# A change to a kernel

A Trainium2 kernel in raw Bass. Each change is traced through the code before it is run; then its result is given, and at the end why.

## The inputs

From the reference program:

~~~python
kernel_name = 'mk_adj_preln_d1_adj_r2_326f29'
_drawn_inputs = setup_inputs
def setup_inputs(seed: int=0):
    np.random.seed(seed)
    _w = jnp.asarray
    def _rec_inputs():
        import jax
        import jax.numpy as jnp
        _gk = jax.random.key(seed)
        x = -0.0006058 + 1.001 * jax.random.normal(jax.random.fold_in(_gk, 1), (4096, 128), jnp.float32)
        _w = (1.0 + jnp.arange(4096, dtype=jnp.float32)) ** (-0.5)
        _w = _w / _w.mean()
        _pij = jnp.clip(0.00390625 * _w[:, None] * _w[None, :], 0.0, 1.0)
        _a = jax.random.uniform(jax.random.fold_in(_gk, 2), (4096, 4096)) < _pij
        adj = _a.astype(jnp.int32)
        return (x, adj)
    x, adj = _rec_inputs()
    def _L0_gnn_setup():
        import jax, jax.numpy as jnp
        import numpy as np
        N, F = (4000, 128)
        NEG_SLOPE = 0.2
        key = jax.random.key(seed)
        k1, k2, k3, k4, k5, k6, k7 = jax.random.split(key, 7)
        node_embeddings = jax.random.normal(k1, (N, F), dtype=jnp.float32)
        adj_matrix = jax.random.randint(k2, (N, N), 0, 2, dtype=jnp.int32)
        s = 1.0 / np.sqrt(F)
        W_w = jax.random.uniform(k3, (F, F), dtype=jnp.float32, minval=-s, maxval=s)
        W_b = jax.random.uniform(k4, (F,), dtype=jnp.float32, minval=-s, maxval=s)
        s2 = 1.0 / np.sqrt(2 * F)
        a_src = jax.random.uniform(k5, (F,), dtype=jnp.float32, minval=-s2, maxval=s2)
        a_dst = jax.random.uniform(k6, (F,), dtype=jnp.float32, minval=-s2, maxval=s2)
        a_b = jax.random.uniform(k7, (), dtype=jnp.float32, minval=-s2, maxval=s2)
        return {'node_embeddings': node_embeddings, 'adj_matrix': adj_matrix, 'W_w': W_w, 'W_b': W_b, 'a_src': a_src, 'a_dst': a_dst, 'a_b': a_b}
    _L0_gnn_all = _L0_gnn_setup()
    _L0_gnn_in = {k: v for k, v in _L0_gnn_all.items() if k in ('W_w', 'W_b', 'a_src', 'a_dst', 'a_b')}
    del _L0_gnn_all
    return {'x': x, 'adj': adj, 'L0_gnn_W_w': _L0_gnn_in['W_w'], 'L0_gnn_W_b': _L0_gnn_in['W_b'], 'L0_gnn_a_src': _L0_gnn_in['a_src'], 'L0_gnn_a_dst': _L0_gnn_in['a_dst'], 'L0_gnn_a_b': _L0_gnn_in['a_b']}
def setup_inputs(seed=0):
    import zlib
    import numpy as np
    out = dict(_drawn_inputs(seed))
    spreads = {}
    factors = {'L0_gnn_a_src': 8.0, 'L0_gnn_a_dst': 5.812}
    for name, (base, spread) in spreads.items():
        noise = np.random.default_rng([zlib.crc32(name.encode()), seed]).standard_normal(out[name].shape)
        drawn = base * np.exp(spread * noise) if base else spread * noise
        out[name] = jnp.asarray(drawn.astype(out[name].dtype))
    for name, factor in factors.items():
        out[name] = (out[name] * factor).astype(out[name].dtype)
    return out
~~~

## The kernel

This version passes the check below. Parts that the changes do not touch are left out, as marked.

~~~python
from contextlib import ExitStack
import concourse.bass as bass
from concourse import mybir
def graph_attention_kernel(nc, x, adj, weights, out):
    f32, f16, f8 = mybir.dt.float32, mybir.dt.float16, mybir.dt.float8e4
    i32, u32 = mybir.dt.int32, mybir.dt.uint32
    ALU = mybir.AluOpType
    ACT = mybir.ActivationFunctionType
    AX = mybir.AxisListType
    N, F = x.shape
    P = 128
    Q, C, B, K = 4, 8, 32, 4
    TILES = N // P
    EPS, SLOPE = 1e-5, 0.2
    ONE = 2.0 ** 14
    H_NORM = float(F) ** 0.5 * 1.001
    MASKED = -3e38
    SPREAD = 10.0
    H_LIMIT = 1e15
    PAD = F + 1
    S, T_ = PAD, PAD + 1
    GLOB = 5
    SMALL = F + 4 + P + GLOB
    ONE8 = 56.0
    EDGE = 0x38383838
    HG = 3
    H_GROUPS = -(-TILES // HG)
    POOL_XN = (2, 4, 5, 7)
    DVE_HALVES = (3,)
    ACT_HALVES = {0: 2, 3: 4, 5: 5, 7: 6}
    LATE_S = 3
    WARM, WARM_AGAIN = 20, 9
    RING = 4
    FILL = 16 * Q
    QUADRANTS = (0, 2, 1, 3)
    SP_PART, POOL_PART = (0, 1), (2, 3)
    FIRST = 8 + RING
    LEAD = RING - 1
    ACT_SIGNS = (1, 2)
    DIVIDE = 6
    EVICT = 9
    AHEAD = 16 + DIVIDE + RING
    FULL = C - -(-AHEAD // 8)
    ADDED, STORED = AHEAD + 2, AHEAD + 3
    x_v = x.rearrange("(q c b k) f -> q b c (k f)", q=Q, c=C, b=B, k=K)
    adj_q = adj.rearrange("(h i c a k) (q j) -> c k h q a i j", h=2, i=2, c=C, a=B, k=K, q=Q)
    adj_rows = adj.rearrange("(q c b k) j -> c k q b j", q=Q, c=C, b=B, k=K)
    out_q = out.rearrange("(q c b k) f -> c q b (k f)", q=Q, c=C, b=B, k=K)
    out_rows = out.rearrange("(q c b k) f -> c k q b f", q=Q, c=C, b=B, k=K)
    ctx = ExitStack()
    with ctx:
        def sb(name, shape, dt=f32):
            return ctx.enter_context(nc.sbuf_tensor(name, shape, dt))
        def sem(name):
            return ctx.enter_context(nc.semaphore(name))
        x_sb = sb("x_sb", [P, TILES, F])
        xn = sb("xn", [P, TILES, F])
        AT = sb("AT", [P, 2, C, 512], u32)
        hT = AT[:, 1].bitcast(f32).rearrange("p c i -> p (c i)")
        raw = sb("raw", [P, RING, 2, 1024], i32)
        adj8 = sb("adj8", [P, RING, 2048], f8)
        lo_mask = sb("lo_mask", [P, RING, 512], u32)
        hi_mask = sb("hi_mask", [P, RING, 512], u32)
        BD = sb("BD", [P, TILES, 2, 2, PAD], f16)
        nt_col = sb("nt_col", [P, TILES])
        BD_col = sb("BD_col", [P, 2, TILES])
        AC_col = sb("AC_col", [P, 2, TILES])
        red = sb("red", [P, 3])
        top3 = sb("top3", [3, 1])
        glob_w = sb("glob_w", [3, GLOB])
        glob = sb("glob", [P, GLOB])
# ... lines 72 to 76 left out
        H = sb("H", [P, TILES, F + 3])
# ... lines 78 to 99 left out
        s_bc = sb("s_bc", [P, N])
        flag = sb("flag", [P, 4], i32)
        t_bc = s_bc
        g_adj = raw[:, 0:2].rearrange("p r s j -> p (r s j)")
        g_pen = AT[:, 0].bitcast(f32).rearrange("p c i -> p (c i)")
        g_e = xn.rearrange("p t f -> p (t f)")
        g_pt = lo_mask[:, 0:2].bitcast(f32).rearrange("p r (k i) -> p r k i", k=K)
# ... lines 107 to 109 left out
        ps = ctx.enter_context(nc.psum_tensor("ps", [P, 8, 512], f32))
# ... lines 111 to 145 left out
        tables_hi_ready = sem("tables_hi_ready")
        raw_in = [sem(f"raw_in{i}") for i in range(RING)]
        raw_by_pool = [sem(f"raw_by_pool{i}") for i in range(RING)]
        raw_converted = sem("raw_converted")
        halves_turned = sem("halves_turned")
        act_signs = sem("act_signs")
        dve_signs = sem("dve_signs")
        lo_masks = sem("lo_masks")
        masks_ready = sem("masks_ready")
        steps_used = sem("steps_used")
        group_done = sem("group_done")
# ... lines 157 to 171 left out
        g_out_stored = sem("g_out_stored")
        def converted(h):
            of_dve = len([i for i in DVE_HALVES if i <= h])
            return (dve_converted, of_dve) if h in DVE_HALVES else (raw_converted, h + 1 - of_dve)
        block = ctx.enter_context(nc.Block())
        @block.sync
        def _(sp):
            sp.dma_start(small[:], weights[:, :]).then_inc(small_in, 16)
            for i in range(4):
                for q in QUADRANTS:
                    sp.dma_start(x_sb[B * q:B * q + B, 2 * K * i:2 * K * i + 2 * K, :]
                                 .rearrange("p (c k) f -> p c (k f)", k=K),
                                 x_v[q, :, 2 * i:2 * i + 2, :]).then_inc(x_in[i], 16)
            def load(h, c, k, pair, part):
                for q in part:
                    sp.dma_start(raw[B * q:B * q + B, h % RING], adj_q[c, k, pair, q]).then_inc(raw_in[h % RING], 16)
            for h in range(FIRST):
                if h >= RING:
                    sp.wait_ge(*converted(h - RING))
                load(h, h // 8, h % 8 // 2, h % 2, QUADRANTS)
            sp.wait_ge(flag_ready, 1)
            fast = sp.value_load(flag[0:1, 0:1], min_val=0, max_val=1)
            with sp.If(fast == 1):
                sp.sem_inc(res_stored, 64)
                def store(m):
                    sp.wait_ge(res_ready, 4 * m + (K + 4))
                    for q in QUADRANTS:
                        sp.dma_start(out_q[m, q], res[B * q:B * q + B].rearrange("p k f -> p (k f)")
                                     ).then_inc(res_stored, 16)
                def loads(m, r0, r1):
                    for r in range(r0, r1):
                        sp.wait_ge(raw_converted, 8 * m + (r - RING))
                        load(r, m + r // 8, r % 8 // 2, r % 2, SP_PART)
                loads(0, FIRST, STORED)
                with sp.Fori(0, FULL) as m:
                    store(m)
                    loads(m, STORED, STORED + 8)
                store(FULL)
                loads(FULL, STORED, 8 * (C - FULL))
                for m in range(FULL + 1, C):
                    store(m)
                sp.wait_ge(res_stored, 64 + 64 * C)
            with sp.Else():
                for i in range(RING):
                    sp.wait_ge(raw_in[i], FILL * 3)
                sp.sem_inc(g_out_stored, 16)
                with sp.Fori(0, C) as c:
                    for k in range(K):
                        t = c * K + k
                        sp.wait_ge(g_adj_free, t + 1)
                        sp.dma_start(g_adj[:], adj_rows[c, k]).then_inc(g_adj_in, 16)
                        sp.wait_ge(g_out_ready, t + 2)
                        sp.dma_start(out_rows[c, k], g_out).then_inc(g_out_stored, 16)
                sp.wait_ge(g_out_stored, 16 * TILES + 16)
        @block.scalar
        def _(act):
# ... lines 228 to 230 left out
            nc.scalar.activation(vec[:, 1:2], vec[:, 0:1], ACT.Sqrt).then_inc(ssq_ready, 1)
            def convert(h):
                act.wait_ge(raw_in[h % RING], h // RING * FILL + FILL)
                if h >= RING:
                    act.wait_ge(halves_turned, h - RING + 1)
                nc.scalar.activation(adj8[:, h % RING, :], raw[:, h % RING].rearrange("p s j -> p (s j)"),
                                     ACT.Sign, saturate=False).then_inc(raw_converted, 1)
            convert(0)
            act.wait_ge(var_ready, 1)
            nc.scalar.activation(rstd[:], var[:], ACT.Sqrt).then_inc(std_ready, 1)
            nc.scalar.activation(vec[:, 7:8], vec[:, 0:1], ACT.Exp, scale=0.0)
            convert(1)
            def spread_s(g):
                act.wait_ge(sbc_in_psum, g + 1)
                nc.scalar.activation(s_bc[:, 512 * g:512 * g + 512], ps[:, 5 + g % 2, :], ACT.Identity,
                                     bias=bias_row[:, F:F + 1]).then_inc(sbc_ready, 1)
            for g in range(8):
# ... lines 248 to 250 left out
                    act.wait_ge(weights_ready, 2)
                if 1 <= g <= LATE_S:
                    spread_s(g - 1)
                if g in ACT_HALVES:
                    convert(ACT_HALVES[g])
            def signs_of(c, r, ss, count):
                signs = lo_mask[:, r % RING].bitcast(mybir.dt.int8).rearrange("p (i k) -> p k i", k=K)
                for k in range(count):
                    last = nc.scalar.activation(signs[:, k], s_bc[:, bass.ds(ss * 512, 512)], ACT.Sign,
                                                bias=H[:, K * c + k, T_:T_ + 1])
                last.then_inc(act_signs, 1)
            convert(7)
            spread_s(3)
            act.wait_ge(glob_ready, 1)
            nc.scalar.activation(BD_col[:, 0], t_col, ACT.Exp, bias=glob[:, 0:1])
            nc.scalar.activation(BD_col[:, 1], t_col, ACT.Exp, bias=glob[:, 1:2], scale=SLOPE).then_inc(BD_ready, 1)
            act.wait_ge(AC_logs, 1)
            nc.scalar.activation(AC_col[:], AC_col[:], ACT.Exp).then_inc(AC_ready, 1)
            def tables_hi(c):
                for t in range(K * c, K * c + K):
                    for part in range(2):
                        last = nc.scalar.activation(BD[:, t, part, 0, :], H[:, t, 0:PAD], ACT.Copy,
                                                    scale=BD_col[:, part, t:t + 1])
                last.then_inc(tables_hi_ready, 1)
            act.wait_ge(H_ready, H_GROUPS)
            act.wait_ge(BD_ready, 1)
            tables_hi(0)
            spread_s(4)
            spread_s(5)
            act.wait_ge(H_ready, -(-K * LEAD // HG))
            act.wait_ge(sbc_ready, 1)
            signs_of(0, 0, 0, ACT_SIGNS[0])
            spread_s(6)
            spread_s(7)
            act.wait_ge(flag_ready, 1)
            fast = act.value_load(flag[0:1, 0:1], min_val=0, max_val=1)
            with act.If(fast == 1):
                def bytes_of(m, r, first=False):
                    if r < RING and first:
                        act.wait_ge(raw_in[r % RING], 3 * FILL)
                    else:
                        act.wait_ge(raw_in[r % RING], m * FILL + (FILL // 2 * (r // RING) + 3 * FILL))
                        act.wait_ge(raw_by_pool[r % RING], m * FILL + FILL // 2 * (r // RING))
                    act.wait_ge(halves_turned, 8 * m + (r + 5))
                    act.sem_inc(act_gate, 1)
                    nc.scalar.activation(adj8[:, r % RING, :], raw[:, r % RING].rearrange("p s j -> p (s j)"),
                                         ACT.Sign, saturate=False).then_inc(raw_converted, 1)
                def evict(m):
                    for k in range(K):
                        if k < K - 1:
                            act.wait_ge(group_done, 3 * m + (k + 1))
                        else:
                            act.wait_ge(steps_used, 8 * m + (8 + RING))
                        if k == 0:
                            act.wait_ge(sums_read, m + 1)
                        act.sem_inc(act_gate, 1)
                        nc.scalar.activation(ga[:, k, :], ps[:, k, 0:2 * PAD], ACT.Copy,
                                             scale=AC_col[:, 0, bass.ds(4 * m + k, 1)]).then_inc(ga_ready, 1)
                def step(m, r, build=False, turn=True, lag=0):
                    if turn and r != EVICT:
                        bytes_of(m, r - lag, first=build and r - lag < RING)
                    act.wait_ge(steps_used, 8 * m + (r + 1))
                    act.sem_inc(act_gate, 1)
                    signs_of(r % 8, r, m + r // 8, ACT_SIGNS[r % 2])
                    if build and r < 7:
                        tables_hi(r + 1)
                    if r == EVICT:
                        evict(m)
                        if turn:
                            bytes_of(m, r - lag)
                act.wait_ge(AC_ready, 1)
                tables_hi(1)
                signs_of(1, 1, 0, ACT_SIGNS[1])
                bytes_of(0, 0, first=True)
                signs_of(2, 2, 0, ACT_SIGNS[0])
                tables_hi(2)
                bytes_of(0, 1, first=True)
                tables_hi(3)
                for r in range(LEAD, 8):
                    step(0, r, build=True, lag=1)
                act.wait_ge(sbc_ready, 8)
                step(0, 8, lag=1)
                step(0, 9, lag=1)
                bytes_of(0, 9)
                step(0, 10)
                with act.Fori(1, C - 2) as m:
                    for r in range(LEAD, LEAD + 8):
                        step(m, r)
                for r in range(LEAD, LEAD + 8):
                    step(C - 2, r, turn=r < 8)
                for r in range(LEAD, 8):
                    step(C - 1, r, turn=False)
                evict(C - 1)
            with act.Else():
                for g in range(8):
                    act.wait_ge(tbc_in_psum, g + 1)
                    nc.scalar.activation(t_bc[:, 512 * g:512 * g + 512], ps[:, 4 + g % 2, :], ACT.Identity,
                                         bias=bias_row[:, F + 1:F + 2]).then_inc(tbc_ready, 1)
                with act.Fori(0, TILES) as t:
                    act.wait_ge(g_e_ready, t + 1)
                    nc.scalar.activation(g_e[:, :], g_e[:, :], ACT.Exp, bias=g_max[:, 1:2]).then_inc(g_p_ready, 1)
# ... lines 352 to 354 left out
                            act.wait_ge(g_pt_used, t * 8 + (g + 7))
                        nc.scalar.copy(g_pt[:, g % 2], ps[:, g % 2, :].rearrange("p (a b) -> p a b", a=4)
                                       ).then_inc(g_pT_ready, 1)
        @block.vector
        def _(dve):
            order = [0]
            def link(ins):
                order[0] += 1
                ins.then_inc(dve_order, 1)
                dve.wait_ge(dve_order, order[0])
            V = nc.vector
            at_v = AT[:].rearrange("p x c (k q a) -> p x k q c a", k=K, q=Q)
            def turn(parity, r):
                for i in range(2):
                    last = V.transpose(at_v[:, parity, r // 2, 2 * (r % 2) + i],
                                       adj8[:, r % RING, 1024 * i:1024 * i + 1024].bitcast(u32)
                                       .rearrange("p (c b) -> p c b", c=C))
                last.then_inc(halves_turned, 1)
            V.memset(ones[:], 1.0)
            V.memset(red[:], 0.0)
            V.memset(H[:, :, 0:1], ONE)
            def statistics(t):
                if t % 8 == 0:
                    dve.wait_ge(x_in[t // 8], 64)
                return V.bn_stats(stats[:, t, :], x_sb[:, t, :])
            def link_past(t, ins):
                order[0] += 1
                ins.then_inc(dve_order, 1)
                statistics(t)
                dve.wait_ge(dve_order, order[0])
# ... lines 385 to 392 left out
            link_past(10, V.tensor_scalar(red[:, 2:3], vec[:, 3:4], 1e-15, 1e37, ALU.max, ALU.min))
            link_past(11, V.tensor_scalar(vec[:, 4:5].bitcast(i32), red[:, 2:3].bitcast(i32), 0x7F800000, None,
                                          ALU.bitwise_and))
            link_past(12, V.reciprocal(vec[:, 5:6], vec[:, 4:5]))
# ... lines 397 to 402 left out
            for t in range(15, TILES):
                last = statistics(t)
            link(last)
            V.tensor_tensor(var[:], stats[:, :, 2], stats[:, :, 5], ALU.add)
            V.tensor_tensor(mean[:], stats[:, :, 1], stats[:, :, 4], ALU.add)
# ... lines 408 to 423 left out
            def take_H(i):
                dve.wait_ge(H_in_psum, i + 1)
                n = min(HG, TILES - HG * i)
                V.tensor_tensor(H[:, HG * i:HG * i + n, 1:F + 3],
                                ps[:, 2 + i % 3, 0:n * (F + 2)].rearrange("p (a f) -> p a f", a=n),
                                bias_row[:].unsqueeze(1).to_broadcast([P, n, F + 2]), ALU.add).then_inc(H_ready, 1)
            def convert(h):
                dve.wait_ge(raw_in[h % RING], h // RING * FILL + FILL)
                if h >= RING:
                    dve.wait_ge(halves_turned, h - RING + 1)
                V.tensor_scalar(adj8[:, h % RING, :].bitcast(mybir.dt.uint8),
                                raw[:, h % RING].rearrange("p s j -> p (s j)"),
                                0.0, ONE8, ALU.not_equal, ALU.mult).then_inc(dve_converted, 1)
            def normalise(g):
                for t in range(4 * g, 4 * g + 4):
                    last = V.tensor_scalar(xn[:, t, :], x_sb[:, t, :], mean[:, t:t + 1], rstd[:, t:t + 1],
                                           ALU.subtract, ALU.mult)
                last.then_inc(xn_ready, 1)
            taken = 0
            for g in range(10):
# ... lines 444 to 451 left out
                if g == 2:
                    normalise(6)
                while taken < H_GROUPS and (min(HG * taken + HG, TILES) <= 4 * (g - 1) or g == 9):
                    take_H(taken)
                    taken += 1
                if 1 <= g < 6:
                    if g - 1 in DVE_HALVES:
                        convert(g - 1)
                    dve.wait_ge(*converted(g - 1))
                    turn(0, g - 1)
            dve.wait_ge(H_ready, H_GROUPS)
            V.tensor_reduce(red[:, 0:1], t_col, AX.X, ALU.max)
            link(V.tensor_scalar(nt_col[:], t_col, -1.0, None, ALU.mult))
            V.tensor_reduce(red[:, 1:2], nt_col[:], AX.X, ALU.max).then_inc(red_ready, 1)
            def signs_of(c, r, ss, ks):
                signs = lo_mask[:, r % RING].bitcast(mybir.dt.uint8).rearrange("p (i k) -> p k i", k=K)
                for k in ks:
                    last = V.tensor_scalar(signs[:, k], s_bc[:, bass.ds(ss * 512, 512)],
                                           nt_col[:, K * c + k:K * c + k + 1], ONE8, ALU.is_lt, ALU.mult)
                return last
            def masks_of(r, n, adjT):
                dve.wait_ge(dve_signs, n)
                dve.wait_ge(act_signs, n)
                V.scalar_tensor_tensor(out=lo_mask[:, r % RING], in0=adjT, scalar=EDGE, in1=lo_mask[:, r % RING],
                                       op0=ALU.bitwise_and, op1=ALU.bitwise_and).then_inc(lo_masks, 1)
                dve.wait_ge(lo_masks, n)
                V.scalar_tensor_tensor(out=hi_mask[:, r % RING], in0=adjT, scalar=EDGE, in1=lo_mask[:, r % RING],
                                       op0=ALU.bitwise_and, op1=ALU.bitwise_xor).then_inc(masks_ready, 1)
            dve.wait_ge(*converted(5))
            turn(0, 5)
            dve.wait_ge(red_in_psum, 1)
            link(V.tensor_reduce(top3[:], ps[0:3, 7, 0:P], AX.X, ALU.max))
            V.tensor_scalar(glob_w[:], glob_from, top3[:], None, ALU.mult).then_inc(glob_w_ready, 1)
            dve.wait_ge(*converted(6))
            turn(0, 6)
            dve.wait_ge(glob_in_psum, 1)
            V.tensor_copy(glob[:], ps[:, 7, 0:GLOB]).then_inc(glob_ready, 1)
            dve.wait_ge(glob_ready, 1)
            V.tensor_scalar(tmp[:], s_col, 0.8, glob[:, 4:5], ALU.mult, ALU.add)
            link(V.tensor_scalar(vec[:, 8:9], glob[:, 3:4], H_LIMIT, None, ALU.is_le))
            V.tensor_scalar(AC_col[:, 0], tmp[:], 0.0, None, ALU.min)
            V.tensor_scalar(AC_col[:, 1], tmp[:], -1.0, 0.0, ALU.mult, ALU.min).then_inc(AC_logs, 1)
            V.scalar_tensor_tensor(out=flag[:, 0:1], in0=glob[:, 2:3], scalar=SPREAD, in1=vec[:, 8:9],
                                   op0=ALU.is_le, op1=ALU.mult).then_inc(flag_ready, 1)
            signs_of(0, 0, 0, (1, 2, 3)).then_inc(dve_signs, 1)
            dve.wait_ge(*converted(7))
            turn(0, 7)
            dve.wait_ge(halves_turned, 8)
            masks_of(0, 1, AT[:, 0, 0, :])
            dve.wait_ge(flag_ready, 1)
            fast = dve.value_load(flag[0:1, 0:1], min_val=0, max_val=1)
            with dve.If(fast == 1):
                dve.sem_inc(banks_free, 4)
                dve.sem_inc(sums_read, 1)
                def tables_lo(c):
                    dve.wait_ge(BD_ready, 1)
                    dve.wait_ge(tables_hi_ready, c + 1)
                    for t in range(K * c, K * c + K):
                        for part in range(2):
                            last = V.scalar_tensor_tensor(out=BD[:, t, part, 1, :], in0=H[:, t, 0:PAD],
                                                          scalar=BD_col[:, part, t:t + 1], in1=BD[:, t, part, 0, :],
                                                          op0=ALU.mult, op1=ALU.subtract)
                    last.then_inc(D_ready, 1)
                def turn_next(m, parity, r):
                    if r == 8:
                        dve.wait_ge(masks_ready, 8 * m + 8)
                    dve.wait_ge(raw_converted, 8 * m + (r + 8))
                    turn((parity + r // 8 + 1) % 2, r % 8)
                def evict(m):
                    for k in range(K):
                        dve.wait_ge(ga_ready, 4 * m + (k + 1))
                        V.scalar_tensor_tensor(out=acc[:, k, :], in0=ps[:, 4 + k, 0:2 * PAD],
                                               scalar=AC_col[:, 1, bass.ds(4 * m + k, 1)], in1=ga[:, k, :],
                                               op0=ALU.mult, op1=ALU.add).then_inc(banks_free, 1)
                def step(m, parity, r, build=False, turned=True, lag=0):
                    c, ss = r % 8, m + r // 8
                    dve.wait_ge(steps_used, 8 * m + (r + 1))
                    signs_of(c, r, ss, range(ACT_SIGNS[c % 2], K)).then_inc(dve_signs, 1)
                    if turned and r != EVICT:
                        turn_next(m, parity, r - lag)
                    if build:
                        tables_lo(c)
                        dve.wait_ge(D_ready, c + 1)
                    if c == 0:
                        dve.wait_ge(halves_turned, 8 * ss + 8)
                    if r == EVICT:
                        evict(m)
                    masks_of(r, 8 * m + (r + 1), AT[:, (parity + r // 8) % 2, c, :])
                    if turned and r == EVICT:
                        turn_next(m, parity, r - lag)
                def divide(m):
                    dve.wait_ge(banks_free, 4 * m + 8)
                    V.tensor_tensor(tot[:, :, 0:PAD], acc[:, :, 0:PAD], acc[:, :, PAD:2 * PAD],
                                    ALU.add).then_inc(sums_read, 1)
                    dve.wait_ge(sums_read, m + 2)
                    V.reciprocal(tot[:, :, PAD], tot[:, :, 0]).then_inc(divisors_ready, 1)
                    dve.wait_ge(divisors_ready, m + 1)
                    dve.wait_ge(res_ready, 4 * m + 4)
                    for k in range(K):
                        V.scalar_tensor_tensor(out=attn[:, k, :], in0=tot[:, k, 1:PAD],
                                               scalar=tot[:, k, PAD:PAD + 1], in1=e_bc[:],
                                               op0=ALU.mult, op1=ALU.mult).then_inc(attn_ready, 1)
                def finish(m):
                    dve.wait_ge(res_ready, 4 * m + 4)
                    def scale(k):
                        dve.wait_ge(divisors_ready, m + k + 1)
                        V.scalar_tensor_tensor(out=attn[:, k, :], in0=tot[:, k, 1:PAD],
                                               scalar=tot[:, k, PAD:PAD + 1], in1=e_bc[:],
                                               op0=ALU.mult, op1=ALU.mult).then_inc(attn_ready, 1)
                    for k in range(K):
                        dve.wait_ge(ga_ready, 4 * m + (k + 1))
                        V.scalar_tensor_tensor(out=acc[:, k, :], in0=ps[:, 4 + k, 0:2 * PAD],
                                               scalar=AC_col[:, 1, 4 * m + k:4 * m + k + 1],
                                               in1=ga[:, k, :], op0=ALU.mult, op1=ALU.add).then_inc(banks_free, 1)
                        if k:
                            scale(k - 1)
                        dve.wait_ge(banks_free, 4 * m + (k + 5))
                        V.tensor_tensor(tot[:, k, 0:PAD], acc[:, k, 0:PAD], acc[:, k, PAD:2 * PAD],
                                        ALU.add).then_inc(sums_read, 1)
                        dve.wait_ge(sums_read, m + (k + 2))
                        V.reciprocal(tot[:, k, PAD:PAD + 1], tot[:, k, 0:1]).then_inc(divisors_ready, 1)
                    scale(K - 1)
                dve.wait_ge(AC_ready, 1)
                tables_lo(0)
                step(0, 0, 1, build=True, turned=False)
                turn_next(0, 0, 0)
                step(0, 0, 2, build=True, turned=False)
                turn_next(0, 0, 1)
                for r in range(LEAD, 8):
                    step(0, 0, r, build=True, lag=1)
                dve.wait_ge(sbc_ready, 8)
                step(0, 0, 8, lag=1)
                step(0, 0, 9, lag=1)
                turn_next(0, 0, 9)
                step(0, 0, 10)
                with dve.Fori(0, (C - 4) // 2) as pair:
                    for odd in (1, 0):
                        m = 2 * pair + (2 - odd)
                        for r in range(LEAD, LEAD + 8):
                            if r == DIVIDE:
                                divide(2 * pair + (1 - odd))
                            step(m, odd, r)
                for m in (C - 3, C - 2):
                    for r in range(LEAD, LEAD + 8):
                        if r == DIVIDE:
                            divide(m - 1)
                        step(m, m % 2, r, turned=m < C - 2 or r < 8)
                for r in range(LEAD, 8):
                    if r == DIVIDE:
                        divide(C - 2)
                    step(C - 1, 1, r, turned=False)
                finish(C - 1)
            with dve.Else():
                dve.wait_ge(halves_turned, 8)
                dve.wait_ge(tables_hi_ready, 1)
                V.tensor_scalar(w_dst_bc[:], ones[:], w_aug[:, F + 1:F + 2], None, ALU.mult).then_inc(w_dst_ready, 1)
                dve.wait_ge(tbc_ready, 8)
                pen_v = g_pen[:].rearrange("p (c k q b) -> p q c b k", c=C, k=K, q=Q)
                adj_v = g_adj[:].rearrange("p (q c b k) -> p q c b k", q=Q, c=C, b=B)
                base = order[0]
                LINKS = 6
                dve.sem_inc(g_adj_free, 1)
                dve.sem_inc(g_out_ready, 1)
                with dve.Fori(0, TILES) as t:
                    step = [0]
                    def glink(ins):
                        step[0] += 1
                        ins.then_inc(dve_order, 1)
                        dve.wait_ge(dve_order, t * LINKS + (base + step[0]))
                    dve.wait_ge(g_adj_in, t * 16 + 16)
                    for q in range(Q):
                        last = V.tensor_scalar(pen_v[:, q], adj_v[:, q], 0.0, MASKED, ALU.is_equal, ALU.mult)
                    last.then_inc(g_adj_free, 1)
                    dve.wait_ge(g_pt_used, t * 8 + 8)
                    glink(V.tensor_scalar(g_e[:, :], t_bc[:], H[:, bass.ds(t, 1), S], None, ALU.add))
# ... lines 627 to 639 left out
        def _(pool):
            def normalise(g):
                at = slice(4 * g, 4 * g + 4)
                nc.gpsimd.tensor_tensor(xn[:, at, :], x_sb[:, at, :], mean[:, at].unsqueeze(2).to_broadcast([P, 4, F]),
                                        ALU.subtract).then_inc(pool_order, 1)
                pool.wait_ge(pool_order, POOL_XN.index(g) + 1)
                nc.gpsimd.tensor_tensor(xn[:, at, :], xn[:, at, :], rstd[:, at].unsqueeze(2).to_broadcast([P, 4, F]),
                                        ALU.mult).then_inc(pool_xn_ready, 1)
            pool.wait_ge(rstd_ready, 1)
            for g in POOL_XN:
                normalise(g)
            pool.wait_ge(flag_ready, 1)
            fast = pool.value_load(flag[0:1, 0:1], min_val=0, max_val=1)
            with pool.If(fast == 1):
                def loads(m, r0, r1):
                    for r in range(r0, r1):
                        pool.wait_ge(raw_converted, 8 * m + (r - RING))
                        for q in POOL_PART:
                            pool.dma_start(raw[B * q:B * q + B, r % RING],
                                           adj_q[m + r // 8, r % 8 // 2, r % 2, q]).then_inc(raw_by_pool[r % RING], 16)
                def residual(m):
                    pool.wait_ge(res_stored, m * 64 + 64)
                    for k in range(K):
                        pool.wait_ge(attn_ready, 4 * m + (k + 1))
                        nc.gpsimd.tensor_tensor(res[:, k, :], attn[:, k, :],
                                                x_sb[:, bass.ds(4 * m + k, 1), :].rearrange("p o f -> p (o f)"),
                                                ALU.add).then_inc(res_ready, 1)
                pool.sem_inc(res_ready, 4)
                loads(0, FIRST, ADDED)
                with pool.Fori(0, FULL) as m:
                    residual(m)
                    loads(m, ADDED, ADDED + 8)
                residual(FULL)
                loads(FULL, ADDED, 8 * (C - FULL))
                for m in range(FULL + 1, C):
                    residual(m)
        @block.tensor
        def _(pe):
            T = nc.tensor
# ... lines 679 to 688 left out
            def spread_s(g):
                if g >= 2:
                    pe.wait_ge(sbc_ready, g - 1)
                T.matmul(ps[:, 5 + g % 2, :], w_src_bc[:], hT[:, 512 * g:512 * g + 512],
                         start=True, stop=True).then_inc(sbc_in_psum, 1)
            for g in range(9):
                if g < 8:
# ... lines 696 to 701 left out
                    for a in range(4):
                        last = T.transpose(ps[:, g % 2, P * a:P * a + P], xn[:, 4 * g + a, :], ident)
                    last.then_inc(xnT_in_psum, 1)
                if g >= 1:
                    if g == 1:
# ... lines 707 to 710 left out
                    for t in range(4 * g - 4, 4 * g):
                        i, a = t // HG, t % HG
                        if a == 0 and i >= 3:
                            pe.wait_ge(H_ready, i - 2)
                        last = T.matmul(ps[:, 2 + i % 3, a * (F + 2):(a + 1) * (F + 2)], hT[:, P * t:P * t + P],
                                        w_aug[:], start=True, stop=True)
                        if a == HG - 1 or t == TILES - 1:
                            last.then_inc(H_in_psum, 1)
            spread_s(3)
            spread_s(4)
# ... lines 721 to 731 left out
            with pe.If(fast == 1):
                pe.wait_ge(sbc_ready, 8)
                pe.sem_inc(steps_used, RING)
                tables = BD[:].rearrange("p t x y f -> p t x (y f)")
                with pe.Fori(0, C) as ss:
                    for c in range(C):
                        pe.wait_ge(masks_ready, 8 * ss + (c + 1))
                        pe.sem_inc(pe_gate, 1)
                        los = lo_mask[:, c % RING].bitcast(f8).rearrange("p (i k) -> p k i", k=K)
# ... lines 741 to 743 left out
                        for g in range(K):
                            if c == 0:
                                pe.wait_ge(banks_free, 4 * ss + (g + 1))
                                pe.sem_inc(pe_gate, 1)
                            for k in range(K):
                                first, final = c == 0 and k == 0, c == C - 1 and k == K - 1
                                T.matmul(ps[:, g, 0:2 * PAD], his[:, k, P * g:P * g + P], tables[:, K * c + k, 0],
                                         start=first, stop=final)
                                last = T.matmul(ps[:, 4 + g, 0:2 * PAD], los[:, k, P * g:P * g + P],
                                                tables[:, K * c + k, 1], start=first, stop=final)
                            if c == C - 1 and g < K - 1:
                                last.then_inc(group_done, 1)
                        last.then_inc(steps_used, 1)
            with pe.Else():
                pe.wait_ge(w_dst_ready, 1)
# ... lines 759 to 766 left out
                with pe.Fori(0, TILES) as t:
                    pe.wait_ge(g_p_ready, t + 1)
                    for g in range(9):
                        if g < 8:
                            if g >= 2:
                                pe.wait_ge(g_pT_ready, t * 8 + g - 1)
                            for k in range(K):
                                n = P * (K * g + k)
                                last = T.transpose(ps[:, g % 2, P * k:P * k + P], g_e[:, n:n + P], ident)
                            last.then_inc(g_pT_in_psum, 1)
                        if g >= 1:
                            pe.wait_ge(g_pT_ready, t * 8 + g)
                            if g == 1:
                                pe.wait_ge(g_out_ready, t + 1)
                            for k in range(K):
                                last = T.matmul(ps[:, 2, 0:PAD], g_pt[:, (g - 1) % 2, k], H[:, 4 * (g - 1) + k, 0:PAD],
                                                start=(g == 1 and k == 0), stop=(g == 8 and k == K - 1))
                            last.then_inc(g_pt_used, 1)
def _weights(np, inputs):
    shares = np.zeros((128, 5), np.float32)
    shares[:3] = [[-1, -0.2, 1, 0, 0.8], [0, 0, 1, 0, 0], [0, 0, 0, 1, 0]]
    columns = [np.asarray(inputs['L0_gnn_' + n]).reshape(-1, 1) for n in ('W_b', 'a_src', 'a_dst', 'a_b')]
    columns = [np.broadcast_to(c, (128, 1)) for c in columns]
    return np.concatenate([np.asarray(inputs['L0_gnn_W_w']), *columns, np.eye(128, dtype=np.float32), shares], axis=1)
def kernel(**inputs):
# ... lines 792 to 797 left out
    for name, a in (('x', inputs['x']), ('adj', inputs['adj']), ('weights', _weights(_np, inputs))):
        a = _np.ascontiguousarray(a)
        arrays[f"in_{name}"] = a
        args.append(nc.dram_tensor(f"in_{name}", a.shape, _mybir.dt.from_np(a.dtype), kind="ExternalInput").ap())
    shape = inputs['x'].shape
    args.append(nc.dram_tensor("out_0", shape, _mybir.dt.float32, kind="ExternalOutput").ap())
# ... lines 804 to 807 left out
~~~

## The check

Each version is built for the chip and then run in the instruction-level simulator with its race detector on. The run must end, and the outputs must be finite and agree with the reference within bounds. A version can fail by a data race, a semaphore race, a deadlock, NaN or inf, wrong values, a read of memory that it has not written, or a refusal by the build. The simulator fills memory that was never written with NaN and refuses most reads of bytes that still belong to an earlier tile. The race detector takes semaphore waits and drains, with what follows from them, as order. Queue order serves between TensorE's matmuls and transposes, except in the row-tile case below; on another engine it does not order a compute instruction's write after an earlier compute instruction's read, whatever the distance. It also counts as data races, when nothing orders them, two engines on one PSUM bank and 32-partition quadrant, reads included; two matmuls from different row tiles of one tiling mode into one bank and quadrant; and two Pool instructions in which different Q7 cores both read or both write the same 16 partitions, the cores being counted from each operand's start partition. A wait on an engine's compute instruction covers its earlier compute instructions. Most reads of SBUF or PSUM bytes last written under another tensor's name are refused, padding included.

## Change 1, to the kernel above

~~~diff
--- before.py
+++ after.py
@@ -27,23 +27,24 @@
     H_GROUPS = -(-TILES // HG)
     POOL_XN = (2, 4, 5, 7)
     DVE_HALVES = (3,)
-    ACT_HALVES = {0: 2, 3: 4, 5: 5, 7: 6}
+    ACT_HALVES = {0: 2, 3: 4}
     LATE_S = 3
     WARM, WARM_AGAIN = 20, 9
     RING = 4
     FILL = 16 * Q
     QUADRANTS = (0, 2, 1, 3)
     SP_PART, POOL_PART = (0, 1), (2, 3)
-    FIRST = 8 + RING
+    FIRST = 2 * RING
+    LEAD_UNITS = 5
     LEAD = RING - 1
     ACT_SIGNS = (1, 2)
     DIVIDE = 6
     EVICT = 9
-    AHEAD = 16 + DIVIDE + RING
-    FULL = C - -(-AHEAD // 8)
+    AHEAD = 8 + DIVIDE + LEAD_UNITS + RING
     ADDED, STORED = AHEAD + 2, AHEAD + 3
+    FULL = C - -(-STORED // 8)
     x_v = x.rearrange("(q c b k) f -> q b c (k f)", q=Q, c=C, b=B, k=K)
-    adj_q = adj.rearrange("(h i c a k) (q j) -> c k h q a i j", h=2, i=2, c=C, a=B, k=K, q=Q)
+    adj_q = adj.rearrange("(i c a k) (q e j) -> c e k q a i j", i=Q, c=C, a=B, k=K, q=Q, e=2)
     adj_rows = adj.rearrange("(q c b k) j -> c k q b j", q=Q, c=C, b=B, k=K)
     out_q = out.rearrange("(q c b k) f -> c q b (k f)", q=Q, c=C, b=B, k=K)
     out_rows = out.rearrange("(q c b k) f -> c k q b f", q=Q, c=C, b=B, k=K)
@@ -57,7 +58,7 @@
         xn = sb("xn", [P, TILES, F])
         AT = sb("AT", [P, 2, C, 512], u32)
         hT = AT[:, 1].bitcast(f32).rearrange("p c i -> p (c i)")
-        raw = sb("raw", [P, RING, 2, 1024], i32)
+        raw = sb("raw", [P, RING, Q, 512], i32)
         adj8 = sb("adj8", [P, RING, 2048], f8)
         lo_mask = sb("lo_mask", [P, RING, 512], u32)
         hi_mask = sb("hi_mask", [P, RING, 512], u32)
@@ -182,13 +183,13 @@
                     sp.dma_start(x_sb[B * q:B * q + B, 2 * K * i:2 * K * i + 2 * K, :]
                                  .rearrange("p (c k) f -> p c (k f)", k=K),
                                  x_v[q, :, 2 * i:2 * i + 2, :]).then_inc(x_in[i], 16)
-            def load(h, c, k, pair, part):
+            def load(u, ss, e, k, part):
                 for q in part:
-                    sp.dma_start(raw[B * q:B * q + B, h % RING], adj_q[c, k, pair, q]).then_inc(raw_in[h % RING], 16)
+                    sp.dma_start(raw[B * q:B * q + B, u % RING], adj_q[ss, e, k, q]).then_inc(raw_in[u % RING], 16)
             for h in range(FIRST):
                 if h >= RING:
                     sp.wait_ge(*converted(h - RING))
-                load(h, h // 8, h % 8 // 2, h % 2, QUADRANTS)
+                load(h, 0, h // K, h % K, QUADRANTS)
             sp.wait_ge(flag_ready, 1)
             fast = sp.value_load(flag[0:1, 0:1], min_val=0, max_val=1)
             with sp.If(fast == 1):
@@ -201,7 +202,7 @@
                 def loads(m, r0, r1):
                     for r in range(r0, r1):
                         sp.wait_ge(raw_converted, 8 * m + (r - RING))
-                        load(r, m + r // 8, r % 8 // 2, r % 2, SP_PART)
+                        load(r, m + r // 8, r % 8 // K, r % K, SP_PART)
                 loads(0, FIRST, STORED)
                 with sp.Fori(0, FULL) as m:
                     store(m)
@@ -213,7 +214,7 @@
                 sp.wait_ge(res_stored, 64 + 64 * C)
             with sp.Else():
                 for i in range(RING):
-                    sp.wait_ge(raw_in[i], FILL * 3)
+                    sp.wait_ge(raw_in[i], FILL * 2)
                 sp.sem_inc(g_out_stored, 16)
                 with sp.Fori(0, C) as c:
                     for k in range(K):
@@ -259,7 +260,6 @@
                     last = nc.scalar.activation(signs[:, k], s_bc[:, bass.ds(ss * 512, 512)], ACT.Sign,
                                                 bias=H[:, K * c + k, T_:T_ + 1])
                 last.then_inc(act_signs, 1)
-            convert(7)
             spread_s(3)
             act.wait_ge(glob_ready, 1)
             nc.scalar.activation(BD_col[:, 0], t_col, ACT.Exp, bias=glob[:, 0:1])
@@ -286,14 +286,15 @@
             fast = act.value_load(flag[0:1, 0:1], min_val=0, max_val=1)
             with act.If(fast == 1):
                 def bytes_of(m, r, first=False):
-                    if r < RING and first:
-                        act.wait_ge(raw_in[r % RING], 3 * FILL)
+                    u = r + LEAD_UNITS
+                    if u < FIRST and first:
+                        act.wait_ge(raw_in[u % RING], 2 * FILL)
                     else:
-                        act.wait_ge(raw_in[r % RING], m * FILL + (FILL // 2 * (r // RING) + 3 * FILL))
-                        act.wait_ge(raw_by_pool[r % RING], m * FILL + FILL // 2 * (r // RING))
-                    act.wait_ge(halves_turned, 8 * m + (r + 5))
+                        act.wait_ge(raw_in[u % RING], m * FILL + (FILL // 2 * (u // RING - 1) + 2 * FILL))
+                        act.wait_ge(raw_by_pool[u % RING], m * FILL + FILL // 2 * (u // RING - 1))
+                    act.wait_ge(halves_turned, 8 * m + (u - RING + 1))
                     act.sem_inc(act_gate, 1)
-                    nc.scalar.activation(adj8[:, r % RING, :], raw[:, r % RING].rearrange("p s j -> p (s j)"),
+                    nc.scalar.activation(adj8[:, u % RING, :], raw[:, u % RING].rearrange("p s j -> p (s j)"),
                                          ACT.Sign, saturate=False).then_inc(raw_converted, 1)
                 def evict(m):
                     for k in range(K):
@@ -308,7 +309,7 @@
                                              scale=AC_col[:, 0, bass.ds(4 * m + k, 1)]).then_inc(ga_ready, 1)
                 def step(m, r, build=False, turn=True, lag=0):
                     if turn and r != EVICT:
-                        bytes_of(m, r - lag, first=build and r - lag < RING)
+                        bytes_of(m, r - lag, first=build)
                     act.wait_ge(steps_used, 8 * m + (r + 1))
                     act.sem_inc(act_gate, 1)
                     signs_of(r % 8, r, m + r // 8, ACT_SIGNS[r % 2])
@@ -337,7 +338,7 @@
                     for r in range(LEAD, LEAD + 8):
                         step(m, r)
                 for r in range(LEAD, LEAD + 8):
-                    step(C - 2, r, turn=r < 8)
+                    step(C - 2, r)
                 for r in range(LEAD, 8):
                     step(C - 1, r, turn=False)
                 evict(C - 1)
@@ -363,13 +364,11 @@
                 ins.then_inc(dve_order, 1)
                 dve.wait_ge(dve_order, order[0])
             V = nc.vector
-            at_v = AT[:].rearrange("p x c (k q a) -> p x k q c a", k=K, q=Q)
-            def turn(parity, r):
-                for i in range(2):
-                    last = V.transpose(at_v[:, parity, r // 2, 2 * (r % 2) + i],
-                                       adj8[:, r % RING, 1024 * i:1024 * i + 1024].bitcast(u32)
-                                       .rearrange("p (c b) -> p c b", c=C))
-                last.then_inc(halves_turned, 1)
+            at_v = AT[:].rearrange("p x (e c) (k q a) -> p x e k q c a", e=2, k=K, q=Q)
+            def turn(parity, u):
+                V.transpose(at_v[:, parity, u // K, u % K],
+                            adj8[:, u % RING, :].bitcast(u32).rearrange("p (i c b) -> p i c b", i=Q, c=K)
+                            ).then_inc(halves_turned, 1)
             V.memset(ones[:], 1.0)
             V.memset(red[:], 0.0)
             V.memset(H[:, :, 0:1], ONE)
@@ -477,13 +476,9 @@
                 dve.wait_ge(lo_masks, n)
                 V.scalar_tensor_tensor(out=hi_mask[:, r % RING], in0=adjT, scalar=EDGE, in1=lo_mask[:, r % RING],
                                        op0=ALU.bitwise_and, op1=ALU.bitwise_xor).then_inc(masks_ready, 1)
-            dve.wait_ge(*converted(5))
-            turn(0, 5)
             dve.wait_ge(red_in_psum, 1)
             link(V.tensor_reduce(top3[:], ps[0:3, 7, 0:P], AX.X, ALU.max))
             V.tensor_scalar(glob_w[:], glob_from, top3[:], None, ALU.mult).then_inc(glob_w_ready, 1)
-            dve.wait_ge(*converted(6))
-            turn(0, 6)
             dve.wait_ge(glob_in_psum, 1)
             V.tensor_copy(glob[:], ps[:, 7, 0:GLOB]).then_inc(glob_ready, 1)
             dve.wait_ge(glob_ready, 1)
@@ -494,9 +489,7 @@
             V.scalar_tensor_tensor(out=flag[:, 0:1], in0=glob[:, 2:3], scalar=SPREAD, in1=vec[:, 8:9],
                                    op0=ALU.is_le, op1=ALU.mult).then_inc(flag_ready, 1)
             signs_of(0, 0, 0, (1, 2, 3)).then_inc(dve_signs, 1)
-            dve.wait_ge(*converted(7))
-            turn(0, 7)
-            dve.wait_ge(halves_turned, 8)
+            dve.wait_ge(halves_turned, K)
             masks_of(0, 1, AT[:, 0, 0, :])
             dve.wait_ge(flag_ready, 1)
             fast = dve.value_load(flag[0:1, 0:1], min_val=0, max_val=1)
@@ -513,10 +506,11 @@
                                                           op0=ALU.mult, op1=ALU.subtract)
                     last.then_inc(D_ready, 1)
                 def turn_next(m, parity, r):
-                    if r == 8:
-                        dve.wait_ge(masks_ready, 8 * m + 8)
-                    dve.wait_ge(raw_converted, 8 * m + (r + 8))
-                    turn((parity + r // 8 + 1) % 2, r % 8)
+                    u = r + LEAD_UNITS
+                    if u % K == 0:
+                        dve.wait_ge(masks_ready, 8 * m + (u - 4))
+                    dve.wait_ge(raw_converted, 8 * m + u)
+                    turn((parity + u // 8) % 2, u % 8)
                 def evict(m):
                     for k in range(K):
                         dve.wait_ge(ga_ready, 4 * m + (k + 1))
@@ -532,8 +526,8 @@
                     if build:
                         tables_lo(c)
                         dve.wait_ge(D_ready, c + 1)
-                    if c == 0:
-                        dve.wait_ge(halves_turned, 8 * ss + 8)
+                    if c % K == 0:
+                        dve.wait_ge(halves_turned, 8 * ss + (c + K))
                     if r == EVICT:
                         evict(m)
                     masks_of(r, 8 * m + (r + 1), AT[:, (parity + r // 8) % 2, c, :])
@@ -595,14 +589,14 @@
                     for r in range(LEAD, LEAD + 8):
                         if r == DIVIDE:
                             divide(m - 1)
-                        step(m, m % 2, r, turned=m < C - 2 or r < 8)
+                        step(m, m % 2, r)
                 for r in range(LEAD, 8):
                     if r == DIVIDE:
                         divide(C - 2)
                     step(C - 1, 1, r, turned=False)
                 finish(C - 1)
             with dve.Else():
-                dve.wait_ge(halves_turned, 8)
+                dve.wait_ge(halves_turned, LEAD_UNITS)
                 dve.wait_ge(tables_hi_ready, 1)
                 V.tensor_scalar(w_dst_bc[:], ones[:], w_aug[:, F + 1:F + 2], None, ALU.mult).then_inc(w_dst_ready, 1)
                 dve.wait_ge(tbc_ready, 8)
@@ -656,7 +650,7 @@
                         pool.wait_ge(raw_converted, 8 * m + (r - RING))
                         for q in POOL_PART:
                             pool.dma_start(raw[B * q:B * q + B, r % RING],
-                                           adj_q[m + r // 8, r % 8 // 2, r % 2, q]).then_inc(raw_by_pool[r % RING], 16)
+                                           adj_q[m + r // 8, r % 8 // K, r % K, q]).then_inc(raw_by_pool[r % RING], 16)
                 def residual(m):
                     pool.wait_ge(res_stored, m * 64 + 64)
                     for k in range(K):
~~~

### Trace

1. Hunks in order.
- Constants: `ACT_HALVES` loses 5 and 6, `FIRST` 12→8, new `LEAD_UNITS = 5`, `AHEAD` 26→23, `FULL` now from `STORED`.
- `adj_q` becomes (ss, e, k, q) → (a, i, j=512). `raw` becomes [P,4,4,512], same bytes.
- SP: `load` signature, prologue of 8 units, fast-branch `loads`, Else wait `FILL * 2` on `raw_in`.
- ACT: `convert(7)` gone, `bytes_of` by `u = r + 5`, `first=build`, C-2 steps all turn.
- DVE: `at_v` and `turn` use one transpose per unit into a half of `AT[:, parity]`. Turns of 5, 6 and 7 leave the prologue. `halves_turned` waits become K and c+K. `turn_next` gets a new `masks_ready` wait. C-2 turns always. The Else wait is 5.
- Pool: `adj_q` indices.

2. Layout. Old row = h·2048+i·1024+c·128+a·4+k; new row = i·1024+c·128+a·4+k, i in 0..3. That gives 4·8·32·4 = 4096 rows. Columns are q·1024+e·512+j. One unit is [32, 4, 512] per quadrant, matching `raw[B*q:B*q+B, u % RING]`. Indices `r % 8 // K, r % K` give e and k. The layout closes.

3. Transpose operands. `adj8` slot: 2048 bytes = 512 u32 = i4·c4·b32. Output `at_v[:, parity, u // K, u % K]` is [P, q4, c4, a32], three free dims, u32, SBUF to SBUF. Column group e·4+c equals the old c, and position k·128+q·32+a is unchanged. The SBUF page of the Trainium skill allows a four-dimensional pattern taking partitions from dim 0, which this keeps.

4. Counts of `raw_converted`. ACT converts 0, 1, 2, 4 in the prologue (4); DVE converts 3. `bytes_of(0,0)` is unit 5 and gives 5, so unit u gives u. `dve.wait_ge(raw_converted, 8 * m + u)` fits. `converted(4)` is (raw_converted, 4), which fits too.

5. Loads. Unit 8 into slot 0 waits for 8−4 = 4, the conversion of unit 4. Unit 7 waits for `dve_converted` 1. After the prologue each `raw_in` holds 128. Unit 8 needs 128+32·(2−1)=160 and `raw_by_pool` 32: one half-fill each. Unit 16 (m=1, u=8) needs 224 and 96: three half-fills each. Units 5 to 7 take 128 through `first`. This closes.

6. Ranges. AHEAD=23, ADDED=25, STORED=26, FULL=8−4=4. SP: 8..25, then 8m+26..8m+33 for m=0..3 (last 57), then 58..63. Pool: 8..24, then up to 56, then 57..63. ACT: 5..15 in m=0, 16..23 in m=1, up to 56..63 at m=6. No gap and no unit 64.

7. Could SP or Pool hold up a residual forever? Before `store(0)` SP loads unit 25, needing conversion 21, at ACT step (1,8). Pool before `residual(0)` needs conversion 20, at (1,7). `divide(1)`, the first to need residual(0), stands at (2,6). These waits alone make no cycle.

8. `adj8` reuse: `halves_turned` ≥ 8m+(u−3) is the turn of unit u−4, one increment per turn. Reads of AT: c=0 needs units 0..3 of the set, wait 8ss+4; c=4 needs all 8, wait 8ss+8. In m=0, u=8 is already turned before the masks of step 4. This closes.

9. `hT` is `AT[:, 1]`. First write there is unit 8, after `raw_converted` 8, which ACT issues after `spread_s(7)`, itself waiting for PE's last read of `hT`. The wait on 8 covers ACT's earlier instructions. Closed.

10. The new wait `if u % K == 0: dve.wait_ge(masks_ready, 8 * m + (u - 4))`. Question: has DVE produced that many masks when it arrives? `masks_of(r, 8m+r+1)` adds one per step, on DVE itself.
- m=0, u=8: `turn_next(0,0,3)` in `step(0,0,4,lag=1)`. Masks 0..3 done: 4. Wait 4. Passes.
- m=0, u=12: in step 8. Masks 0..7 done: 8. Wait 8. Passes.
- Then step 9, `turn_next(0,0,9)`, step 10: masks 0..10 done, `masks_ready` = 11.
- m=1, first step r=3, lag 0: `signs_of`, then `turn_next(1, 1, 3)`, u=8, wait 8+4 = 12. The twelfth increment is `masks_of(3, 12, ...)`, which comes later in the same `step`, after this wait. DVE holds itself.

11. Can another engine supply the twelfth? Printed code increments `masks_ready` only in `masks_of`. PE waits for `8 * ss + (c + 1)` on it, so an extra increment elsewhere would let PE start before its masks. The former wait at r=8 asked for 8m+8 with exactly 8m+8 available. The buffer being overwritten holds set m−1, so the new wait asks for more than the data requires: 12 where masks 0..3, count 4, would do. It cannot be met in loop order. ACT and PE then starve: ACT waits for later `halves_turned` or `steps_used`, PE for `masks_ready` 12.

12. Is the fast branch taken? The flag asks that max t − min t ≤ 10 and a bound on h. With a_dst scaled by 5.812 and the elements of h, after the ReLU, of deviation near 0.584, t has deviation near 0.584·0.577·2.37 ≈ 0.80; the range of 4096 normals is near 7 deviations, about 5.6. That is below 10, so the likelier side is fast. If the slow branch ran: SP waits 128 on all slots, DVE waits for 5 turns before `g_adj_free`, so `raw` slots 0 and 1 and `AT[:, 0]` are free; that branch looks sound in the printed lines.

13. Remaining places: C-2 turns at r=8..10 supply 61..63, matching step 6. The Pool `adj_q` index m+r//8 reaches at most 7. Left-out lines do not decide the wait in step 10.

14. Forecast: the loads, counts and layout hold. The one fault is DVE at its first looped step, waiting for `masks_ready` 12 with 11 given and the twelfth behind it in its own stream. It is certain on every schedule of the fast branch, so the run should stop in a deadlock. The residual doubt is the branch choice.

Verdict before the run: it deadlocks (chance of passing: 6 in 100).

### Result

The version deadlocked.

~~~text
DeadlockException: Deadlock detected!
simulate(): machine quiescent with 5 timeline(s) still parked — deadlock:
  Core 0: DVE waits for an instruction of its own.
  The program has branches, so an instruction said to be still to come may never run.
  Core 0: DVE is stuck at I-1435 (RegisterAlu, just before kernel.py:369): masks_ready (Sem152) is 11 and must be >= 12. DVE I-1442 (TensorScalarPtr, kernel.py:477) would add 1, but comes 4 instructions after this wait, on the same engine; 36 more instructions would add to it.
  Core 0: ACT is stuck at I-737 (EventSemaphore, just before kernel.py:297): halves_turned (Sem148) is 16 and must be >= 17. DVE I-1437 (StreamTranspose, kernel.py:369) would add 1, but comes 1 instruction after I-1435, where DVE is stuck; 31 more instructions would add to it.
  Core 0: PE is stuck at I-2769 (EventSemaphore, just before kernel.py:744): masks_ready (Sem152) is 11 and must be >= 12. DVE I-1442 (TensorScalarPtr, kernel.py:477) would add 1, but comes 4 instructions after I-1435, where DVE is stuck; 36 more instructions would add to it.
  Core 0: PL is stuck at I-2238 (DMACopy, kernel.py:652): raw_converted (Sem147) is 19 and must be >= 20. ACT I-684 (Activation, kernel.py:297) adds 1 on each pass of its loop, and ACT is stuck in that loop at I-737; 15 more instructions would add to it.
  Core 0: SP is stuck at I-167 (DMACopy, kernel.py:188): raw_converted (Sem147) is 19 and must be >= 20. ACT I-684 (Activation, kernel.py:297) adds 1 on each pass of its loop, and ACT is stuck in that loop at I-737; 15 more instructions would add to it.
~~~

## Trying a fix

Step 10 found this fault. DVE's message shows `masks_ready` at 11, needing 12: the new wait `8 * m + (u - 4)` at m = 1, u = 8. Unit u overwrites set m - 1, so counts 8m - 4 and 8m suffice; `u - 8` covers both without going negative.

~~~diff
--- before.py
+++ after.py
@@ -509,5 +509,5 @@
                     u = r + LEAD_UNITS
                     if u % K == 0:
-                        dve.wait_ge(masks_ready, 8 * m + (u - 4))
+                        dve.wait_ge(masks_ready, 8 * m + (u - 8))
                     dve.wait_ge(raw_converted, 8 * m + u)
                     turn((parity + u // 8) % 2, u % 8)
~~~

In the loop the waits become 8m at r = 3 and 8m + 4 at r = 7, with 8m + 3 and 8m + 7 masks issued before them, so neither waits on a later instruction. They still cover every read of set m - 1 in the overwritten half. At m = 0 the first wait is for 0, which is harmless. The remaining risk is a later fault in loop iterations that the deadlock kept from running. Chance of passing: 85 in 100.

The patched version passed the check.

The run confirms that the lowered wait ends the deadlock and that the fast branch finishes within bounds; the patched version was not run on a chip. The patch cures the fault. `u - 8` asks for four masks more than the last reader, but the `lo_masks` waits in earlier `masks_of` calls already cover them, so no overlap and no part of the change is given up. No hunk was tested alone.

## Why change 1 failed

The deciding rule comes from the code and the message: an in-order stream cannot pass a wait that only its own later instruction meets. Before the change, the wait stood at `r == 8`, by which point all masks of the set being overwritten had been issued. The new wait also comes after the masks of the half that it overwrites, but its count takes in masks of set m, which is not being overwritten. The Trainium skill's page on debugging hangs lists unsatisfiable waits as a cause of hangs, so a chip would hang too (not run).

The trace in hindsight. The forecast was right, and step 10 decided it. One statement about the former wait is false. Step 11 says the former wait had "exactly 8m+8 available". That holds for m from 1 to C - 3, but at m=0 the lag puts `turn_next(0, 0, 8)` in step 9, where `r == EVICT` puts the call after `masks_of`, so ten masks stand against a wait for 8. The finding does not rest on it. Step 8 also overstates a need: c=4 reads only what units 4..7 of the set wrote, although its wait for 8ss+8 covers all eight. Step 12 was an estimate; the result settles that the fast branch is taken. Step 11's claim about the increments rested on the printed lines, and the message names no increment from another engine. The patched version passes with the remaining hunks unchanged, which supports steps 2 to 9 and 13 in the simulator; the slow branch was not exercised.

To carry over. When a software-pipelined wait moves to another step, or its count changes, recount for the prologue and for the looped trips how many increments have been issued before it. A wait that only the same engine's increments can meet must ask for no more than that. It must ask for at least the count of the last reader of the buffer being overwritten, unless another wait or an explicit drain already orders that read.
